# A change to a kernel

A Trainium2 kernel in raw Bass. Each change is traced through the code before it is run; then its result is given, and at the end why.

## The inputs

From the reference program:

~~~python
kernel_name = 'mk_decoder_postln_d2_seqx_r4_fa11b4'
~~~

The reference program's inputs, by name, type and shape:

~~~text
x: float32 [16, 256, 256]
ctx_512: float32 [16, 120, 128]
L0_attn_splat_centers: float32 [16, 16, 16]
L0_attn_splat_deltas: float32 [16, 16, 16]
L0_attn_splat_log_scales: float32 [16, 16]
L0_attn_splat_log_amplitudes: float32 [16, 16]
L0_attn_movement_scale: float32 []
L0_attn_temperature: float32 []
L0_attn_qkv_w: float32 [768, 256]
L0_attn_out_w: float32 [256, 256]
L0_xattn_Wq: float32 [256, 256]
L0_xattn_Wkv: float32 [512, 128]
L0_xattn_Wo: float32 [256, 256]
L0_ffn_router_w: float32 [256, 8]
L0_ffn_router_b: float32 [8]
L0_ffn_expert_w: float32 [8, 256, 256]
L0_ffn_expert_b: float32 [8, 256]
L1_attn_w_qkv: float32 [256, 768]
L1_attn_b_qkv: float32 [768]
L1_attn_w_out: float32 [256, 256]
L1_attn_b_out: float32 [256]
L1_xattn_ln1_g: float32 [256]
L1_xattn_ln1_b: float32 [256]
L1_xattn_ln2_g: float32 [256]
L1_xattn_ln2_b: float32 [256]
L1_xattn_a1_wq: float32 [16, 256, 32]
L1_xattn_a1_wk: float32 [16, 256, 32]
L1_xattn_a1_wv: float32 [16, 256, 32]
L1_xattn_a1_li1_w: float32 [512, 256]
L1_xattn_a1_li1_b: float32 [256]
L1_xattn_a1_lnx_g: float32 [256]
L1_xattn_a1_lnx_b: float32 [256]
L1_xattn_a1_lny_g: float32 [256]
L1_xattn_a1_lny_b: float32 [256]
L1_xattn_a1_ln3_g: float32 [256]
L1_xattn_a1_ln3_b: float32 [256]
L1_xattn_a1_li2_w: float32 [256, 1024]
L1_xattn_a1_li2_b: float32 [1024]
L1_xattn_a1_li3_w: float32 [1024, 256]
L1_xattn_a1_li3_b: float32 [256]
L1_xattn_a2_wq: float32 [16, 256, 32]
L1_xattn_a2_wk: float32 [16, 128, 32]
L1_xattn_a2_wv: float32 [16, 128, 32]
L1_xattn_a2_li1_w: float32 [512, 256]
L1_xattn_a2_li1_b: float32 [256]
L1_xattn_a2_lnx_g: float32 [256]
L1_xattn_a2_lnx_b: float32 [256]
L1_xattn_a2_lny_g: float32 [128]
L1_xattn_a2_lny_b: float32 [128]
L1_xattn_a2_ln3_g: float32 [256]
L1_xattn_a2_ln3_b: float32 [256]
L1_xattn_a2_li2_w: float32 [256, 1024]
L1_xattn_a2_li2_b: float32 [1024]
L1_xattn_a2_li3_w: float32 [1024, 256]
L1_xattn_a2_li3_b: float32 [256]
L1_ffn_expert_sel: float32 [16, 256]
L1_ffn_keys: float32 [16, 256, 64]
L1_ffn_values: float32 [16, 64, 256]
L1_ffn_route_scale: float32 [1]
~~~

## The kernel

This version passes the check below. Parts that the changes do not touch are left out, as marked.

~~~python
from contextlib import ExitStack
import concourse.bass as bass
from concourse import mybir
F32 = mybir.dt.float32
F16 = mybir.dt.float16
BF16 = mybir.dt.bfloat16
ALU = mybir.AluOpType
ACT = mybir.ActivationFunctionType
AX = mybir.AxisListType
P = 128
BATCH, TOK, DM, CTX_TOK, CTX_DIM = 16, 256, 256, 120, 128
LANES = 3
SETS = 2
HEADS = 16
NT = TOK // P
KT = DM // P
EPS = 1e-5
EXPERTS, TOP_EXPERTS, TOP_DIM, TOP_K = 8, 16, 64, 4
# ... lines 19 to 25 left out
W_SCALE = 64.0
P_LOG = 4.1588830833596715
PARTS = ((0, 0), (1, 0), (0, 1))
STAGING = 8
PAIR = 2
BROW, GROW = 32, 64
# ... lines 32 to 35 left out
    def __init__(self, name, dim, keys, scale, causal=False, keep_after=False, splat=False):
        self.name, self.dim, self.keys, self.scale = name, dim, keys, scale
        self.causal, self.keep_after, self.splat = causal, keep_after, splat
        self.tiles = HEADS * dim // P
# ... lines 40 to 61 left out
    def upcoming(self, engine, sem, n=1):
# ... lines 63 to 73 left out
def phase_order():
    phases, at, started = [], {}, 0
    for lane in LANE_ORDER:
# ... lines 77 to 79 left out
        phases.append((k, b, lane))
        at[lane] = k + 1, b
    return phases
LANE = {b: lane for _, b, lane in phase_order()}
PHASES = [(k, b) for k, b, _ in phase_order()]
PHASE = {kb: p for p, kb in enumerate(PHASES)}
NEXT = {b: min((n for n in LANE if n > b and LANE[n] == LANE[b]), default=None) for b in LANE}
ORDER = [(k, b, h) for k, b in PHASES for h in heads_of(ATTNS[k])]
# ... lines 88 to 112 left out
def places(k, b):
    if k > 0:
        first = PHASE[k - 1, b] + 1
        for stage, at in EARLY[k]:
            yield stage, first * TURNS_OF_PHASE + at
    last = PHASE[k, b] - 1 if k < TAIL else first + 1
    late = LATE_SOON[k] if k > 0 and last == first else LATE.get(k, LATE_OTHER)
    for stage, at in late:
        yield stage, last * TURNS_OF_PHASE + at
PLACE = {(chain, stage): at for chain in CHAINS for stage, at in places(*chain)}
FIRST_CHAIN = (0, PHASES[0][1])
def has_stage(engine, stage):
    if stage in VECTOR_ONLY:
        return engine == "vector"
    return stage != "ctx" or engine in ("vector", "gpsimd")
def timetable(engine):
    table = {}
    for (chain, stage), at in sorted(PLACE.items(), key=lambda item: (item[1], item[0][0][0])):
        if chain != FIRST_CHAIN and has_stage(engine, stage):
            table.setdefault(at, []).append(chain)
# ... lines 133 to 144 left out
def decoder(nc, io, out):
    with ExitStack() as ctx:
        def sb(name, shape, dt=F32):
            return ctx.enter_context(nc.sbuf_tensor(name, shape, dt))
        def semaphore(name):
            return ctx.enter_context(nc.semaphore(name))
        def pair(name, tiles, n, partitions=P):
            return sb(name, [partitions, 2, tiles, n], F16)
# ... lines 153 to 157 left out
        w_router = pair("w_router", KT, EXPERTS)
        w_exp = pair("w_exp", EXPERTS * KT, DM)
        b_exp = sb("b_exp", [EXPERTS, 2, DM], F16)
        w_qkv2 = pair("w_qkv2", KT, 3 * DM)
        w_o2 = pair("w_o2", KT, DM)
        bq2 = sb("bq2", [P, 6])
# ... lines 164 to 179 left out
        small = sb("spread_and_rows", [GROW + 2, HID // P, P], F16)
        spread = small[0:TOP_EXPERTS]
        b_rows = small[BROW:BROW + 5, 0:4].rearrange("p (a c) n -> p a (c n)", a=2)
        g_rows = small[GROW:GROW + 2, :].rearrange("p (a c) n -> p a (c n)", a=2)
        r_router = sb("r_router", [P, EXPERTS])
        r_route = sb("r_route", [P, 1])
        ident = sb("ident", [P, P])
        ident_h = sb("ident_h", [P, P], F16)
        mask_q = sb("mask_q", [P, TOK], BF16)
        mask_k = sb("mask_k", [P, P], BF16)
        block16 = sb("block16", [P, 8, 16])
        minus2c = sb("minus2c", [P, KT, P])
        parity = sb("parity", [P, 2])
        zero_one = sb("zero_one", [P, 33], F16)
        inv_var = sb("inv_var", [P, KT])
        w_bias = sb("w_bias", [P, KT])
        k_scale = sb("k_scale", [P, 2, KT])
        s_small = sb("s_small", [P, 16])
        minus_half = sb("minus_half", [P, 2 * NT])
        p_log = sb("p_log", [P, 1])
        pick_row = sb("pick_row", [GROW + 2, 2], F16)
        x = [sb(f"x{s}", [P, NT, DM]) for s in range(LANES)]
        xa = [sb(f"xa{s}", [P, NT, DM]) for s in range(LANES)]
        z = [sb(f"z{s}", [P, NT, DM]) for s in range(2)]
        cx = [sb(f"cx{s}", [P, CTX_DIM]) for s in range(LANES)]
        cxT = [t[:, 0:CTX_TOK] for t in cx]
# ... lines 206 to 212 left out
        cen, dlt = (raw[:, i, 0:4 * 16].rearrange("p (o t s) -> p o t s", o=2, t=KT) for i in range(2))
        o_tok = sb("o_tok", [P, NT, 512])
        p32 = sb("p32", [P, PBUF32, NT * TOK])
# ... lines 216 to 235 left out
        gmw = sb("gmw", [P, NT, EXPERTS])
# ... lines 237 to 242 left out
        w_ready = [semaphore("setup_loaded"), semaphore("rows_loaded")]
        w_count = [0] * 2
        staged = [semaphore(f"staged{b}") for b in range(STAGING)]
        high_made = semaphore("high_made")
        low_made = semaphore("low_made")
        s_const = semaphore("s_const")
        a_full, v_full, o_full = semaphore("a_full"), semaphore("v_full"), semaphore("o_full")
        a_done, v_done, o_done = semaphore("a_done"), semaphore("v_done"), semaphore("o_done")
        x_in = [semaphore(f"x{s}_in") for s in range(LANES)]
        c_in = [semaphore(f"c{s}_in") for s in range(LANES)]
# ... lines 253 to 259 left out
        z_ready = [semaphore(f"z_ready{s}") for s in range(LANES)]
# ... lines 261 to 264 left out
        nmax_ready = semaphore("nmax_ready")
        exps_ready = semaphore("exps_ready")
        best_ready, four_ready = semaphore("best_ready"), semaphore("four_ready")
        xa_ready = semaphore("xa_ready")
        dve_step = semaphore("dve_step")
        out_ready = semaphore("out_ready")
        out_done = [semaphore(f"out{s}_done") for s in range(2)]
        counts = Counts()
        one, sent, upcoming, bank_of = counts.one, counts.sent, counts.upcoming, counts.bank_of
        def load(e, i, dst, src):
            e.dma_start(dst, src).then_inc(w_ready[i], 16)
            w_count[i] += 16
        def rows(ap, kt):
# ... lines 278 to 286 stand in the diff
            tiles, n = src.shape[0] // P, src.shape[1]
            view = src.rearrange("(t p) n -> p t n", p=P)
            step_t, step_n = max(1, 512 // n), min(n, 512)
            for t in range(0, tiles, step_t):
                nt = min(step_t, tiles - t)
                for c in range(0, n, step_n):
                    m = min(step_n, n - c)
                    chunks.append((w[:, :, first + t:first + t + nt, c:c + m], view[:, t:t + nt, c:c + m], nt, m))
        for w, name in ((w_qkv0, "qkv0"), (w_o0, "o0"), (w_q1, "q1"), (w_kv1, "kv1"), (w_o1, "o1"),
                        (w_router, "router")):
            add_weight(w, io[name])
        for n in range(EXPERTS):
            add_weight(w_exp, io["expert_w"][n], n * KT)
        for w, name in ((w_qkv2, "qkv2"), (w_o2, "o2")):
            add_weight(w, io[name])
        for a in range(2):
            for w, name in ((w_aq, f"wq{a}"), (w_ak, f"wk{a}"), (w_av, f"wv{a}"), (w_li1, f"li1_{a}"),
                            (w_li2, f"li2_{a}"), (w_li3, f"li3_{a}")):
                add_weight(w[a], io[name])
        for w, name in ((w_sel, "sel"), (w_keys, "keys"), (w_vals, "values")):
            add_weight(w, io[name])
# ... lines 308 to 338 stand in the diff
            def _(e):
                g = nc.gpsimd
                made = [0]
                def step(instruction):
                    made[0] += 1
                    instruction.then_inc(s_const, 1)
                    e.wait_ge(s_const, made[0])
                for t in (ident, ident_h, mask_k, mask_q):
                    step(g.memset(t[:], 0.0))
                for t in (block16[:], spread, minus_half[:], zero_one[:]):
                    step(g.memset(t, 1.0))
                for t in (ident, ident_h):
                    step(g.affine_select(out=t[:, :], in_=t[:, :], compare_op=ALU.not_equal, fill=1.0,
# ... lines 352 to 356 left out
                step(g.affine_select(out=block16[:, :, :], in_=block16[:, :, :], compare_op=ALU.is_ge, fill=0.0,
                                     base=0, pattern=[[-16, 8], [0, 16]], channel_multiplier=1))
                step(g.affine_select(out=block16[:, :, :], in_=block16[:, :, :], compare_op=ALU.is_ge, fill=0.0,
# ... lines 360 to 366 left out
                step(g.memset(minus_half[:, :], -0.5))
                step(g.memset(p_log[:, :], P_LOG))
                for part in range(2):
                    for s in range(SETS):
                        step(g.memset(val[s][:, part, :, 32:33], 1.0 - part))
                step(g.memset(lg[:, :, 8:16], LOW))
                step(g.memset(lgv[:, :, :], LOW))
                step(g.memset(pe16[:, :, 16:24], -1.0))
                step(g.memset(pv[:, :, :], -1.0))
                step(g.memset(gm[:, :, :], 0.0))
            n_const = len("ident ident_h mask_k mask_q".split()) + 4 + 2 + 6
            s_act = semaphore("s_act")
# ... lines 379 to 389 stand in the diff
            def _(e):
                v = nc.vector
                made = [0]
                def step(instruction):
# ... lines 394 to 438 stand in the diff
        with nc.Block() as block:
            freed, ready, raw_order, low_banks, high = {}, {}, [], [], {}
            def moved(*what):
                return freed[what]
            def was_split(*what):
                return ready[what]
            def has_high(*what):
                return high.get(what, freed[what])
            def low_made_of(g):
                on_pool = low_on_pool(g)
                return pp_ready if on_pool else ps_ready, sum(low_on_pool(m) == on_pool for m in range(g + 1))
            def loads_of(b):
                return sum(LANE[n] == LANE[b] for n in range(b + 1))
# ... lines 452 to 454 left out
            def _(e):
# ... lines 456 to 458 left out
                def slot(which, *what, by="act"):
# ... lines 460 to 464 left out
                    taken.append(({"act": a_done, "dve": d_done, "v": v_done}[by], times[by]))
                    freed[what] = taken[-1]
                    if by == "dve":
                        ready[what] = taken[-1]
                        low_banks.append((len(taken) - 1) % RING)
                        high[what] = high_ready, len(low_banks)
                    return (ring_a if which == "a" else ring_v)[(len(taken) - 1) % RING]
                def to_raw(*what):
                    times["split"] += 1
                    ready[what] = split_done, times["split"]
                    raw_order.append(what)
                def product_of_banks(o, stationary, moving, halves, start):
                    for half, split_half in enumerate(halves):
# ... lines 478 to 494 left out
                def stream(ps, times):
                    for _ in range(times):
                        mm(ps[:, :], ident_h[:, :], w_exp[:, 0, 0:2, :].rearrange("p t n -> p (t n)"),
# ... lines 498 to 518 left out
                def feature_major(ws, col, tiles, src, n_in, n_tok, *what, by="act", low=None):
                    if by == "act":
                        to_raw(*what)
                        if tiles == 4:
# ... lines 523 to 525 left out
                    for m in range(0, tiles, 2):
# ... lines 527 to 535 left out
                def token_major(ws, col, cols, src, n_in, tiles, which, *what, k0=0, bias=None, by="act", low=None, halves=None):
                    ps = slot(which, *what, by=by)
                    for i, (t0, n) in enumerate(tiles):
                        o = ps[0:n, i * cols:(i + 1) * cols]
                        if bias is not None:
                            for part in range(2):
                                mm(o, ident_h[BROW:BROW + 5, BROW + bias:BROW + bias + 1].broadcast_to([5, n]), b_rows[:, part, :],
                                   start=part == 0, stop=False)
                        if halves is not None:
                            last = product_of_banks(o, lambda xp, m: src[:, xp, m, t0:t0 + n],
                                                    lambda wp, m: ws[:, wp, k0 + m, col:col + cols],
                                                    halves if i == 0 else (None, None), bias is None)
                            continue
                        last = product(o, lambda xp, m: src[:, xp, m, t0:t0 + n],
                                       lambda wp, m: ws[:, wp, k0 + m, col:col + cols], n_in,
# ... lines 551 to 560 left out
                def row_scores(pair):
# ... lines 562 to 567 left out
                    banks.append(slot("v", "max", pair[1]))
# ... lines 569 to 576 left out
                    if a.causal:
                        for ps in banks:
                            for c in (0, P):
                                mm(ps[:, c:c + P], ident_h[:, :], mask_q[:, c:c + P], start=False, stop=False)
                            mm(ps[:, TOK + P:2 * TOK], ident_h[:, :], mask_q[:, 0:P], start=False, stop=True
                               ).then_inc(v_full, one(v_full))
                def exact_scores(pair):
                    k, b, _ = ORDER[pair[0]]
# ... lines 585 to 587 left out
                    for j, (k0, n) in enumerate(a.key_tiles):
# ... lines 589 to 596 left out
                    for g, ps in zip(pair, banks):
                        h = ORDER[g][2]
                        rows = ps[0:n, :].rearrange("p (j c) -> p j c", j=NT)
                        if a.causal:
                            blocks = rows[:, :, 0:P]
                            mm(blocks, ident_h[:, :], mask_k[:, :].rearrange("p (a n) -> p a n", a=1
                                                                             ).broadcast_to([P, NT, P]),
                               start=False, stop=False)
                        for i in range(NT):
# ... lines 606 to 610 left out
                            moving = ident_h[:, :]
                            if a.causal and i == 0:
                                pass
                            else:
                                moving = moving.rearrange("p (a n) -> p a n", a=1).broadcast_to([P, times, P])
                            last = mm(o, negm[:, h * NT + i:h * NT + i + 1].broadcast_to([P, n]), moving,
                                      start=False, stop=i == NT - 1)
                        last.then_inc(a_full, one(a_full))
                def weighted_values(g):
                    k, b, h = ORDER[g]
                    a, s = ATTNS[k], PHASE[k, b] % SETS
                    D = a.dim
# ... lines 623 to 697 left out
                def between_attentions(k, b):
# ... lines 699 to 759 left out
                    if k == 0:
                        e.wait_ge(x_in[s], 16 * loads_of(b))
# ... lines 762 to 818 left out
            def _(e):
# ... lines 820 to 871 left out
                def value_tiles(a, s):
                    cols = HEADS * a.dim
# ... lines 874 to 878 left out
                def exponentials(g):
# ... lines 880 to 885 left out
                    cols = TOK * len(a.key_tiles) - (P if a.causal else 0)
                    act(p32[0:n, g % PBUF32, 0:cols], ps[0:n, 0:cols], ACT.Exp, bias=p_log[0:n, :], scale=a.scale)
                    act(prob[0:n, 0, g % PBUF, 0:cols], ps[0:n, 0:cols], ACT.Exp, bias=p_log[0:n, :],
                        scale=a.scale).then_inc(a_done, one(a_done))
                def hidden_layer(k, name, function, bias=None):
                    for part in range(2):
                        at = next_half()
                        for m in range(0, 4, 2):
                            e.wait_ge(a_full, upcoming(e, a_full))
                            ps = ring_a[bank_of(e, a_full)]
                            if bias is None:
                                last = act(raw[:, at + m:at + m + 2, :], ps[:, :].rearrange("p (t n) -> p t n", t=2),
                                           function, scale=1 / W_SCALE)
# ... lines 899 to 906 left out
                def between_attentions(k, b):
                    s = PHASE[k, b] % SETS if k < TAIL else None
                    if k > 0:
                        a = ATTNS[k - 1]
                        if a.causal:
# ... lines 912 to 914 left out
                            to_features(ps, oT, at, scaled(None, bq2[:, 4:6])).then_inc(a_done, one(a_done))
# ... lines 916 to 944 left out
                    if k == 5:
# ... lines 946 to 948 left out
                        act(ex[:, :, :], ring_a[bank_of(e, a_full)][:, 0:NT * TOP_EXPERTS].rearrange(
                            "p (t n) -> p t n", t=NT), ACT.Exp, scale=-1 / W_SCALE).then_inc(a_done, one(a_done))
# ... lines 951 to 960 left out
                    else:
# ... lines 962 to 970 left out
                        if i == 1:
                            e.wait_ge(a_full, upcoming(e, a_full))
                            ps = ring_a[bank_of(e, a_full)]
                            for dst in (yT[:, 0, 0, 0:CTX_TOK], raw[:, at + 2, 0:CTX_TOK]):
                                last = act(dst, ps[:, 0:CTX_TOK], ACT.Identity, bias=by[i][:, 0:1],
                                           scale=gy[i][:, 0:1])
# ... lines 977 to 1018 left out
            def _(e):
                v = nc.vector
                moves = [0]
                def flat(t):
                    return t[:, :, :].rearrange("p t f -> p (t f)")
                norms = [0]
                def norm_begin(src, n=P, nt=NT, twice=False):
# ... lines 1026 to 1034 left out
                    if twice:
                        v.tensor_scalar(veps[i][0:n, nt:2 * nt], mv[i][0:n, 0:nt, 1], 1.0 + EPS, EPS * EPS,
                                        ALU.mult, ALU.add).then_inc(dve_step, one(dve_step))
# ... lines 1038 to 1040 left out
                def norm_end(number, src, dst, ready=dve_step, n=P, nt=NT):
                    i = (number - 1) % 2
                    e.wait_ge(rstd_ready, number)
                    for t in range(nt):
                        v.tensor_scalar(dst[0:n, t, :], src[0:n, t, :], mv[i][0:n, t, 0:1], rstd[i][0:n, t:t + 1],
                                        ALU.subtract, ALU.mult).then_inc(ready, one(ready))
                    e.wait_ge(ready, sent(ready))
                def norm_end_with_gain(number, src, dst, c=0):
# ... lines 1049 to 1053 left out
                    for t in range(NT):
                        v.scalar_tensor_tensor(dst[:, t, :], src[:, t, :], mv[i][:, t, 0:1], rows[:, 0:DM],
                                               ALU.subtract, ALU.mult).then_inc(dve_step, one(dve_step))
                    for t in range(NT):
                        e.wait_ge(dve_step, begun + 1 + t)
                        signal = dve_step if t < NT - 1 else v_done
                        v.scalar_tensor_tensor(dst[:, t, :], dst[:, t, :], rstd[i][:, c + t:c + t + 1], rows[:, DM:2 * DM],
                                               ALU.mult, ALU.add).then_inc(signal, one(signal))
# ... lines 1062 to 1065 left out
                def split(src, high, low, scale=None):
# ... lines 1067 to 1070 left out
                    v.tensor_scalar(high, src, scale, None, ALU.mult).then_inc(dve_step, one(dve_step))
# ... lines 1072 to 1119 left out
                def split_values(a, k, b):
                    s = PHASE[k, b] % SETS
                    cols = HEADS * a.dim
# ... lines 1123 to 1130 left out
                def row_maxima(g):
                    k, b, h = ORDER[g]
                    e.wait_ge(v_full, upcoming(e, v_full))
                    v.tensor_reduce(
                        negm[:, h * NT:(h + 1) * NT],
                        ring_v[bank_of(e, v_full)][:, :].rearrange("p (t n) -> p t n", t=NT)[:, :, 0:ATTNS[k].keys],
                        AX.X, ALU.max, negate=True).then_inc(v_done, one(v_done))
                def low_exponentials(g):
# ... lines 1139 to 1141 left out
                    cols = TOK * len(a.key_tiles) - (P if a.causal else 0)
                    low_part(prob[0:rows, 1, g % PBUF, 0:cols], p32[0:rows, g % PBUF32, 0:cols],
                             prob[0:rows, 0, g % PBUF, 0:cols]).then_inc(ps_ready, one(ps_ready))
                def normalise(g):
# ... lines 1146 to 1154 left out
                    v.reciprocal(recip[:, :, 0:n], o[:, :, :, D]).then_inc(dve_step, one(dve_step))
                    e.wait_ge(dve_step, sent(dve_step))
                    dst = o_tok[:, :, first * D:(h + 1) * D].rearrange("p t (h d) -> p t h d", d=D)
# ... lines 1158 to 1160 left out
                def add_bank(dst, other, scale=1 / W_SCALE):
                    e.wait_ge(v_full, upcoming(e, v_full))
                    ps = ring_v[bank_of(e, v_full)][:, :].rearrange("p (t n) -> p t n", t=NT)
                    v.scalar_tensor_tensor(dst[:, :, :], ps, scale, other[:, :, :],
                                           ALU.mult, ALU.add).then_inc(v_done, one(v_done))
                    e.wait_ge(v_done, sent(v_done))
                def hidden_layer(name, k, b, hidT, dst, gated=False):
                    for part in range(2):
# ... lines 1169 to 1172 left out
                        for m in (0, 2):
                            e.wait_ge(*moved(name + str(part), k, b, m))
                            tiles = raw[:, at + m:at + m + 2, :]
# ... lines 1176 to 1185 left out
                def choose_best():
                    e.wait_ge(v_full, upcoming(e, v_full))
                    v.scalar_tensor_tensor(
# ... lines 1189 to 1191 left out
                        ALU.mult, ALU.add).then_inc(v_done, one(v_done))
                    e.wait_ge(v_done, sent(v_done))
                    for t in range(NT):
                        v.max(top8[:, t], lg[:, t, 0:EXPERTS]).then_inc(dve_step, one(dve_step))
                    e.wait_ge(dve_step, sent(dve_step))
                    v.tensor_copy(lgv[:, :, 0:1], top8[:, :, 0:1]).then_inc(dve_step, one(dve_step))
                    v.tensor_scalar(nmax[:, :], top8[:, :, 0], -1.0, None, ALU.mult).then_inc(nmax_ready, one(nmax_ready))
# ... lines 1199 to 1202 left out
                    v.tensor_scalar(gm[:, :, 0:EXPERTS], mr[:, :, 0:EXPERTS], MARK, None, ALU.is_equal).then_inc(dve_step, one(dve_step))
                    e.wait_ge(exps_ready, upcoming(e, exps_ready))
                    v.reciprocal(gate[:, :], esum[:, :]).then_inc(dve_step, one(dve_step))
                    e.wait_ge(dve_step, sent(dve_step))
                    for t in range(NT):
                        v.tensor_scalar(gm[:, t, 0:EXPERTS], gm[:, t, 0:EXPERTS], gate[:, t:t + 1],
                                        None, ALU.mult).then_inc(dve_step, one(dve_step))
# ... lines 1210 to 1214 left out
                def choose_four(k, b):
                    e.wait_ge(*moved("sel", k, b))
                    v.tensor_scalar(ex[:, :, :], ex[:, :, :], 1.0, None, ALU.add).then_inc(dve_step, one(dve_step))
                    e.wait_ge(dve_step, sent(dve_step))
                    v.reciprocal(pe16[:, :, 0:16], ex[:, :, :]).then_inc(dve_step, one(dve_step))
# ... lines 1220 to 1224 left out
                    v.tensor_reduce(gate[:, :], top8[:, :, 0:TOP_K], AX.X, ALU.add).then_inc(dve_step, one(dve_step))
# ... lines 1226 to 1230 left out
                    v.reciprocal(gate[:, :], gate[:, :]).then_inc(dve_step, one(dve_step))
                    e.wait_ge(dve_step, sent(dve_step))
                    v.tensor_scalar(gate[:, :], gate[:, :], r_route[:, 0:1], None, ALU.mult).then_inc(dve_step, one(dve_step))
                    v.scalar_tensor_tensor(gm[:, :, :], mr[:, :, 0:16], 2.0, pe16[:, :, 0:16],
                                           ALU.is_equal, ALU.mult).then_inc(dve_step, one(dve_step))
# ... lines 1236 to 1245 left out
                def between_attentions(k, b):
                    s = LANE[b]
                    zk = None if k < 3 else z[z_of(k, b)]
                    if k > 0:
# ... lines 1250 to 1266 left out
                        else:
                            wait_sent(k, b)
                            add_bank(xs, xa[s])
# ... lines 1270 to 1273 left out
                        if k == 3:
                            norm_end_with_gain(number, x[s], xa[s], NT)
                            norm_end(number, x[s], x[s])
                            number = norm_begin(xa[s])
                            yield
                            wait_sent(k, b)
                            norm_end(number, xa[s], zk, z_ready[s])
                            yield
                    if k == 2:
# ... lines 1283 to 1286 left out
                        for n in range(EXPERTS):
# ... lines 1288 to 1293 left out
                            for t in range(NT):
                                signal = dve_step if t < NT - 1 else v_done
                                v.scalar_tensor_tensor(x[s][:, t, :], ps[:, t * DM:(t + 1) * DM],
                                                       gmw[:, t, n:n + 1], x[s][:, t, :],
                                                       ALU.mult, ALU.add).then_inc(signal, one(signal))
# ... lines 1299 to 1304 left out
                    if k == 4:
                        e.wait_ge(c_in[s], 16 * 2 * loads_of(b))
# ... lines 1307 to 1311 left out
                    if k >= 4:
# ... lines 1313 to 1316 left out
                        yield from hidden_layer("hidden", k, b, hidT, xa[s])
                        if k == 4:
                            number = norm_begin(xa[s])
                            yield
                            norm_end_with_gain(number, xa[s], xa[s])
                            number = norm_begin(xa[s])
                            yield
                            norm_end(number, xa[s], zk, z_ready[s])
                            yield
                        else:
                            v.tensor_tensor(flat(zk), flat(x[s]), flat(xa[s]), ALU.add).then_inc(x_free, one(x_free))
# ... lines 1328 to 1348 left out
                    if k == 1:
                        e.wait_ge(c_in[s], 16 * (2 * loads_of(b) - 1))
                        split(cxT[s], yT[:, 0, 0, 0:CTX_TOK], yT[:, 1, 0, 0:CTX_TOK]
# ... lines 1352 to 1363 left out
                    for what in ("q", "k"):
                        if a.splat:
                            at = next_half(what + "_raw", k, b)
                            v.tensor_tensor(raw[:, at + KT:at + 2 * KT, :], raw[:, at:at + 2, :],
                                            raw[:, at:at + 2, :], ALU.mult).then_inc(split_done, one(split_done))
# ... lines 1369 to 1377 left out
                for _ in between[FIRST_CHAIN]:
# ... lines 1379 to 1395 left out
            def _(e):
                g = nc.gpsimd
                def root(n=P, nt=NT, twice=False):
                    e.wait_ge(var_ready, upcoming(e, var_ready))
                    i = sent(rstd_ready) % 2
                    cols = 2 * nt if twice else nt
                    g.tensor_tensor(rstd[i][0:n, 0:cols], veps[i][0:n, 0:cols],
                                    minus_half[0:n, 0:cols], ALU.pow).then_inc(rstd_ready, one(rstd_ready))
                def low_exponentials(m):
# ... lines 1405 to 1407 left out
                    cols = TOK * len(a.key_tiles) - (P if a.causal else 0)
                    g.tensor_tensor(prob[0:n, 1, m % PBUF, 0:cols], p32[0:n, m % PBUF32, 0:cols],
                                    prob[0:n, 0, m % PBUF, 0:cols], ALU.subtract).then_inc(pp_ready, one(pp_ready))
# ... lines 1411 to 1420 left out
                def between_attentions(k, b):
                    s = LANE[b]
# ... lines 1423 to 1437 left out
                    if k >= 4:
                        g.tensor_tensor(xa[s][:, :, :], xa[s][:, :, :], xs,
                                        ALU.add).then_inc(xa_ready, one(xa_ready))
# ... lines 1441 to 1457 left out
                for _ in between[FIRST_CHAIN]:
# ... lines 1459 to 1470 left out
            def _(e):
                def fetch(dst, src, sem):
                    e.dma_start(dst, src).then_inc(sem, 16)
                def rows_of(t, b):
                    return t[b].rearrange("(t p) f -> p t f", p=P)
                def fetch_x(b, last=None):
                    if last is not None:
                        e.wait_ge(*moved("x", last))
                    fetch(x[LANE[b]][:, :, :], rows_of(io["x"], b), x_in[LANE[b]])
                def fetch_ctx_t(b, last=None):
                    if last is not None:
                        e.wait_ge(*moved("yT", 4, last))
                    fetch(cxT[LANE[b]], io["ctx_t"][b], c_in[LANE[b]])
                def fetch_ctx(b):
                    e.wait_ge(*was_split("xT", 1, b))
                    fetch(cx[LANE[b]][0:CTX_TOK, :], io["ctx"][b], c_in[LANE[b]])
                def send(b):
# ... lines 1488 to 1497 stand in the diff
                    if (k, stage) == (TAIL, "h2") and following is not None:
                        fetch_x(following, b)
                    if (k, stage) == (TAIL, "r3"):
                        send(b)
                    if (k, stage) == (1, "xT"):
                        fetch_ctx(b)
                    if (k, stage) == (4, "xT") and following is not None:
                        fetch_ctx_t(following, b)
                for s in range(2):
                    e.wait_ge(out_done[s], 16 * sum(z_of(TAIL, b) == s for b in range(BATCH)))
def laid_out(i):
    import numpy as np
# ... lines 1510 to 1514 left out
    d = {
        "x": np_("x"),
        "ctx": np_("ctx_512"),
        "ctx_t": np_("ctx_512").transpose(0, 2, 1),
        "centers": np_("L0_attn_splat_centers").reshape(DM, 16),
        "centers_t": np_("L0_attn_splat_centers").transpose(0, 2, 1).reshape(DM, 16),
        "deltas": np_("L0_attn_splat_deltas").reshape(DM, 16),
        "deltas_t": np_("L0_attn_splat_deltas").transpose(0, 2, 1).reshape(DM, 16),
        "log_scales": np_("L0_attn_splat_log_scales").reshape(-1),
        "log_amps": np_("L0_attn_splat_log_amplitudes").reshape(-1),
        "movement": np_("L0_attn_movement_scale").reshape(1),
        "temperature": np_("L0_attn_temperature").reshape(1),
# ... lines 1527 to 1532 left out
        "router_b": np_("L0_ffn_router_b"),
        "expert_w": np_("L0_ffn_expert_w"),
        "expert_b": np_("L0_ffn_expert_b"),
        "qkv2": np_("L1_attn_w_qkv"),
        "bqkv2": np_("L1_attn_b_qkv"),
# ... lines 1538 to 1542 left out
        "route": np_("L1_ffn_route_scale"),
    }
    for a in range(2):
        pre = f"L1_xattn_a{a + 1}_"
        d[f"ln_g{a}"] = np_(f"L1_xattn_ln{a + 1}_g")
        d[f"ln_b{a}"] = np_(f"L1_xattn_ln{a + 1}_b")
        for w in ("wq", "wk", "wv"):
            d[f"{w}{a}"] = per_head(pre + w)
        for w in ("li1", "li2", "li3"):
            d[f"{w}_{a}"] = np_(f"{pre}{w}_w")
# ... lines 1553 to 1556 left out
    for name in ["log_scales", "log_amps", "bqkv2"] + [
# ... lines 1558 to 1560 left out
def kernel(**inputs):
# ... lines 1562 to 1567 left out
    io = {name: nc.dram_tensor(f"in_{name}", a.shape, _mybir.dt.from_np(a.dtype), kind="ExternalInput").ap()
          for name, a in data.items()}
    out = nc.dram_tensor("out_0", (BATCH, TOK, DM), _mybir.dt.float32, kind="ExternalOutput").ap()
    decoder(nc, io, out)
    r = _run(nc, [arrays], core_ids=[0])
    return r.results[0]["out_0"]
~~~

## The check

Each version is built for the chip and then run in the instruction-level simulator with its race detector on. The run must end, and the outputs must be finite and agree with the reference within bounds. A version can fail by a data race, a semaphore race, a deadlock, NaN or inf, wrong values, a read of memory that it has not written, or a refusal by the build. The simulator fills memory that was never written with NaN and refuses most reads of bytes that still belong to an earlier tile.

## Change 1, to the kernel above

~~~diff
--- before.py
+++ after.py
@@ -278,9 +278,10 @@
             return ap.rearrange("(t p) n -> p t n", p=P) if kt > 1 else ap
         def spread_row(ap):
             return ap.rearrange("(a n) -> a n", a=1).broadcast_to([P, ap.shape[0]])
-        buffers = x + xa + z
+        def place_of(n):
+            return (n - len(chunks)) % STAGING
         def staging(n, tiles, cols):
-            flat = buffers[n % STAGING][:, :, :].rearrange("p a b -> p (a b)")
+            flat = (x + xa + z)[place_of(n)][:, :, :].rearrange("p a b -> p (a b)")
             return flat[:, 0:tiles * cols].rearrange("p (a b) -> p a b", b=cols)
         chunks = []
         def add_weight(w, src, first=0):
@@ -308,31 +309,49 @@
         with nc.Block() as block:
             @block.sync
             def _(e):
-                load(e, 0, cen[:, 0], io["centers"].rearrange("(t p) d -> p t d", p=P))
-                load(e, 0, cen[:, 1], io["centers_t"].rearrange("(t p) d -> p t d", p=P))
-                load(e, 0, dlt[:, 0], io["deltas"].rearrange("(t p) d -> p t d", p=P))
-                load(e, 0, dlt[:, 1], io["deltas_t"].rearrange("(t p) d -> p t d", p=P))
-                load(e, 0, s_small[:, 0:2], io["log_scales"])
-                load(e, 0, s_small[:, 2:4], io["log_amps"])
-                load(e, 0, s_small[:, 4:5], spread_row(io["movement"]))
-                load(e, 0, s_small[:, 5:6], spread_row(io["temperature"]))
-                load(e, 0, p32[0:EXPERTS, 1, 0:DM], io["expert_b"])
-                load(e, 1, r_router[:, :], spread_row(io["router_b"]))
-                load(e, 1, bq2[:, :], io["bqkv2"])
+                def stage(n):
+                    _, src, tiles, cols = chunks[n]
+                    if n >= STAGING:
+                        e.wait_ge(low_made, n + 1 - STAGING)
+                    e.dma_start(staging(n, tiles, cols), src).then_inc(staged[place_of(n)], 16)
+                needed = [
+                    (cen[:, 0], io["centers"].rearrange("(t p) d -> p t d", p=P)),
+                    (cen[:, 1], io["centers_t"].rearrange("(t p) d -> p t d", p=P)),
+                    (dlt[:, 0], io["deltas"].rearrange("(t p) d -> p t d", p=P)),
+                    (dlt[:, 1], io["deltas_t"].rearrange("(t p) d -> p t d", p=P)),
+                    (s_small[:, 0:2], io["log_scales"]),
+                    (s_small[:, 2:4], io["log_amps"]),
+                    (s_small[:, 4:5], spread_row(io["movement"])),
+                    (s_small[:, 5:6], spread_row(io["temperature"])),
+                    (p32[0:EXPERTS, 1, 0:DM], io["expert_b"])]
                 for r, name in enumerate(("bo2", "li1_b0", "li1_b1", "li3_b0", "li3_b1")):
-                    load(e, 0, p32[BROW + r:BROW + r + 1, 0, 0:DM], io[name].rearrange("(a n) -> a n", a=1))
-                load(e, 1, r_route[:, :], spread_row(io["route"]))
+                    needed.append((p32[BROW + r:BROW + r + 1, 0, 0:DM], io[name].rearrange("(a n) -> a n", a=1)))
+                for a in range(2):
+                    for c, name in enumerate(("ln_g", "ln_b")):
+                        needed.append((p32[GROW + a:GROW + a + 1, 0, c * DM:(c + 1) * DM],
+                                       io[f"{name}{a}"].rearrange("(a n) -> a n", a=1)))
+                needed_later = [(r_router[:, :], spread_row(io["router_b"])), (bq2[:, :], io["bqkv2"]),
+                                (r_route[:, :], spread_row(io["route"]))]
                 for a in range(2):
                     for dst, src in ((gx, "lnx_g"), (bx, "lnx_b"), (gy, "lny_g"), (by, "lny_b"),
                                      (g3, "ln3_g"), (b3, "ln3_b"), (b_li2, "li2_b")):
-                        load(e, 1, dst[a][:, :], io[f"{src}{a}"])
-                    for c, name in enumerate(("ln_g", "ln_b")):
-                        load(e, 0, p32[GROW + a:GROW + a + 1, 0, c * DM:(c + 1) * DM],
-                             io[f"{name}{a}"].rearrange("(a n) -> a n", a=1))
-                for n, (_, src, tiles, cols) in enumerate(chunks):
-                    if n >= STAGING:
-                        e.wait_ge(low_made, n + 1 - STAGING)
-                    e.dma_start(staging(n, tiles, cols), src).then_inc(staged[n % STAGING], 16)
+                        needed_later.append((dst[a][:, :], io[f"{src}{a}"]))
+                for n in range(STAGING):
+                    stage(n)
+                for dst, src in needed:
+                    load(e, 0, dst, src)
+                for n in range(STAGING, len(chunks)):
+                    stage(n)
+                    if needed_later and n % 2 == 0:
+                        load(e, 1, *needed_later.pop(0))
+                for dst, src in needed_later:
+                    load(e, 1, dst, src)
+                for b in range(LANES):
+                    e.wait_ge(low_made, len(chunks) - STAGING + LANE[b] + 1)
+                    e.dma_start(x[LANE[b]][:, :, :], io["x"][b].rearrange("(t p) f -> p t f", p=P)).then_inc(
+                        x_in[LANE[b]], 16)
+                for b in range(LANES):
+                    e.dma_start(cxT[LANE[b]], io["ctx_t"][b]).then_inc(c_in[LANE[b]], 16)
                 e.wait_ge(w_ready[0], w_count[0])
                 e.wait_ge(w_ready[1], w_count[1])
             @block.gpsimd
@@ -379,11 +398,13 @@
             s_dv = semaphore("s_dv")
             @block.scalar
             def _(e):
-                e.wait_ge(w_ready[0], w_count[0])
-                nc.scalar.activation(s_small[:, 6:10], s_small[:, 0:4], ACT.Exp).then_inc(s_act, 1)
-                nc.scalar.activation(s_small[:, 10:11], s_small[:, 4:5], ACT.Exp, scale=-1.0).then_inc(s_act, 1)
                 for n, (parts, _, tiles, cols) in enumerate(chunks):
-                    e.wait_ge(staged[n % STAGING], 16 * (n // STAGING + 1))
+                    if n == STAGING:
+                        e.wait_ge(w_ready[0], w_count[0])
+                        nc.scalar.activation(s_small[:, 6:10], s_small[:, 0:4], ACT.Exp).then_inc(s_act, 1)
+                        nc.scalar.activation(s_small[:, 10:11], s_small[:, 4:5], ACT.Exp, scale=-1.0
+                                             ).then_inc(s_act, 1)
+                    e.wait_ge(staged[place_of(n)], 16 * (n // STAGING + 1))
                     nc.scalar.activation(parts[:, 0], staging(n, tiles, cols), ACT.Copy, scale=W_SCALE
                                          ).then_inc(high_made, 1)
             @block.vector
@@ -394,45 +415,48 @@
                     made[0] += 1
                     instruction.then_inc(s_dv, 1)
                     e.wait_ge(s_dv, made[0])
-                e.wait_ge(s_const, n_const)
-                e.wait_ge(w_ready[0], w_count[0])
-                e.wait_ge(s_act, 2)
-                step(v.tensor_scalar(s_small[:, 6:8], s_small[:, 6:8], 0.01, 2.0, ALU.max, ALU.min))
-                step(v.tensor_scalar(s_small[:, 8:10], s_small[:, 8:10], 1e-6, 10.0, ALU.max, ALU.min))
-                step(v.tensor_tensor(s_small[:, 6:8], s_small[:, 6:8], s_small[:, 6:8], ALU.mult))
-                step(v.tensor_scalar(s_small[:, 6:8], s_small[:, 6:8], 1e-8, None, ALU.add))
-                step(v.reciprocal(s_small[:, 6:8], s_small[:, 6:8]))
-                step(v.tensor_scalar(inv_var[:, :], s_small[:, 6:8], -0.5, None, ALU.mult))
-                step(v.tensor_scalar(s_small[:, 10:11], s_small[:, 10:11], 1.0, None, ALU.add))
-                step(v.reciprocal(s_small[:, 10:11], s_small[:, 10:11]))
-                step(v.tensor_scalar(dlt[:, :, :, :], dlt[:, :, :, :], s_small[:, 10:11], 0.2, ALU.mult, ALU.mult))
-                step(v.tensor_tensor(cen[:, :, :, :], cen[:, :, :, :], dlt[:, :, :, :], ALU.add))
-                step(v.tensor_tensor(dlt[:, 0], cen[:, 0], cen[:, 0], ALU.mult))
-                step(v.tensor_reduce(w_bias[:, :], dlt[:, 0], AX.X, ALU.add))
-                step(v.tensor_tensor(w_bias[:, :], w_bias[:, :], inv_var[:, :], ALU.mult))
-                step(v.tensor_scalar(s_small[:, 5:6], s_small[:, 5:6], 0.1, 10.0, ALU.max, ALU.min))
-                step(v.reciprocal(s_small[:, 5:6], s_small[:, 5:6]))
-                step(v.tensor_scalar(s_small[:, 8:10], s_small[:, 8:10], s_small[:, 5:6], None, ALU.mult))
-                for o in range(2):
-                    step(v.tensor_reduce(parity[:, o:o + 1], block16[:, o::2, 0], AX.X, ALU.add))
-                    step(v.tensor_scalar(k_scale[:, o], s_small[:, 8:10], parity[:, o:o + 1], None, ALU.mult))
-                step(v.tensor_scalar(cen[:, 1], cen[:, 1], -2.0, None, ALU.mult))
-                for t in range(KT):
-                    step(v.tensor_tensor(minus2c[:, t].rearrange("p (h s) -> p h s", s=16), block16[:, :, :],
-                                         cen[:, 1, t:t + 1, :].broadcast_to([P, 8, 16]), ALU.mult))
-                step(v.tensor_scalar(b_rows[:, 0, :], p32[BROW:BROW + 5, 0, 0:DM], W_SCALE, None, ALU.mult))
-                step(v.scalar_tensor_tensor(b_rows[:, 1, :], p32[BROW:BROW + 5, 0, 0:DM], W_SCALE, b_rows[:, 0, :],
-                                            ALU.mult, ALU.subtract))
-                step(v.tensor_scalar(pick_row[GROW:GROW + 2, :], ident_h[GROW:GROW + 2, GROW:GROW + 2], 1 / W_SCALE, None,
-                                     ALU.mult))
-                step(v.tensor_scalar(g_rows[:, 0, :], p32[GROW:GROW + 2, 0, :], W_SCALE, None, ALU.mult))
-                step(v.scalar_tensor_tensor(g_rows[:, 1, :], p32[GROW:GROW + 2, 0, :], W_SCALE, g_rows[:, 0, :],
-                                            ALU.mult, ALU.subtract))
-                step(v.tensor_scalar(b_exp[:, 0, :], p32[0:EXPERTS, 1, 0:DM], W_SCALE, None, ALU.mult))
-                step(v.scalar_tensor_tensor(b_exp[:, 1, :], p32[0:EXPERTS, 1, 0:DM], W_SCALE, b_exp[:, 0, :],
-                                            ALU.mult, ALU.subtract))
+                def constants():
+                    e.wait_ge(s_const, n_const)
+                    e.wait_ge(w_ready[0], w_count[0])
+                    e.wait_ge(s_act, 2)
+                    step(v.tensor_scalar(s_small[:, 6:8], s_small[:, 6:8], 0.01, 2.0, ALU.max, ALU.min))
+                    step(v.tensor_scalar(s_small[:, 8:10], s_small[:, 8:10], 1e-6, 10.0, ALU.max, ALU.min))
+                    step(v.tensor_tensor(s_small[:, 6:8], s_small[:, 6:8], s_small[:, 6:8], ALU.mult))
+                    step(v.tensor_scalar(s_small[:, 6:8], s_small[:, 6:8], 1e-8, None, ALU.add))
+                    step(v.reciprocal(s_small[:, 6:8], s_small[:, 6:8]))
+                    step(v.tensor_scalar(inv_var[:, :], s_small[:, 6:8], -0.5, None, ALU.mult))
+                    step(v.tensor_scalar(s_small[:, 10:11], s_small[:, 10:11], 1.0, None, ALU.add))
+                    step(v.reciprocal(s_small[:, 10:11], s_small[:, 10:11]))
+                    step(v.tensor_scalar(dlt[:, :, :, :], dlt[:, :, :, :], s_small[:, 10:11], 0.2, ALU.mult, ALU.mult))
+                    step(v.tensor_tensor(cen[:, :, :, :], cen[:, :, :, :], dlt[:, :, :, :], ALU.add))
+                    step(v.tensor_tensor(dlt[:, 0], cen[:, 0], cen[:, 0], ALU.mult))
+                    step(v.tensor_reduce(w_bias[:, :], dlt[:, 0], AX.X, ALU.add))
+                    step(v.tensor_tensor(w_bias[:, :], w_bias[:, :], inv_var[:, :], ALU.mult))
+                    step(v.tensor_scalar(s_small[:, 5:6], s_small[:, 5:6], 0.1, 10.0, ALU.max, ALU.min))
+                    step(v.reciprocal(s_small[:, 5:6], s_small[:, 5:6]))
+                    step(v.tensor_scalar(s_small[:, 8:10], s_small[:, 8:10], s_small[:, 5:6], None, ALU.mult))
+                    for o in range(2):
+                        step(v.tensor_reduce(parity[:, o:o + 1], block16[:, o::2, 0], AX.X, ALU.add))
+                        step(v.tensor_scalar(k_scale[:, o], s_small[:, 8:10], parity[:, o:o + 1], None, ALU.mult))
+                    step(v.tensor_scalar(cen[:, 1], cen[:, 1], -2.0, None, ALU.mult))
+                    for t in range(KT):
+                        step(v.tensor_tensor(minus2c[:, t].rearrange("p (h s) -> p h s", s=16), block16[:, :, :],
+                                             cen[:, 1, t:t + 1, :].broadcast_to([P, 8, 16]), ALU.mult))
+                    step(v.tensor_scalar(b_rows[:, 0, :], p32[BROW:BROW + 5, 0, 0:DM], W_SCALE, None, ALU.mult))
+                    step(v.scalar_tensor_tensor(b_rows[:, 1, :], p32[BROW:BROW + 5, 0, 0:DM], W_SCALE, b_rows[:, 0, :],
+                                                ALU.mult, ALU.subtract))
+                    step(v.tensor_scalar(pick_row[GROW:GROW + 2, :], ident_h[GROW:GROW + 2, GROW:GROW + 2], 1 / W_SCALE, None,
+                                         ALU.mult))
+                    step(v.tensor_scalar(g_rows[:, 0, :], p32[GROW:GROW + 2, 0, :], W_SCALE, None, ALU.mult))
+                    step(v.scalar_tensor_tensor(g_rows[:, 1, :], p32[GROW:GROW + 2, 0, :], W_SCALE, g_rows[:, 0, :],
+                                                ALU.mult, ALU.subtract))
+                    step(v.tensor_scalar(b_exp[:, 0, :], p32[0:EXPERTS, 1, 0:DM], W_SCALE, None, ALU.mult))
+                    step(v.scalar_tensor_tensor(b_exp[:, 1, :], p32[0:EXPERTS, 1, 0:DM], W_SCALE, b_exp[:, 0, :],
+                                                ALU.mult, ALU.subtract))
                 for n, (parts, _, tiles, cols) in enumerate(chunks):
-                    e.wait_ge(staged[n % STAGING], 16 * (n // STAGING + 1))
+                    if n == STAGING:
+                        constants()
+                    e.wait_ge(staged[place_of(n)], 16 * (n // STAGING + 1))
                     e.wait_ge(high_made, n + 1)
                     v.scalar_tensor_tensor(parts[:, 1], staging(n, tiles, cols), W_SCALE, parts[:, 0],
                                            ALU.mult, ALU.subtract).then_inc(low_made, 1)
@@ -1488,10 +1512,6 @@
                     e.wait_ge(*moved("out", b))
                     s = z_of(TAIL, b)
                     e.dma_start(rows_of(out, b), z[s][:, :, :]).then_inc(out_done[s], 16)
-                for b in range(LANES):
-                    fetch_x(b)
-                for b in range(LANES):
-                    fetch_ctx_t(b)
                 for (chain, stage), _ in sorted(PLACE.items(), key=lambda item: item[1]):
                     k, b = chain
                     following = NEXT[b]
~~~

### Trace

1. Hunks in order.
   - Hunk 1 (278): `buffers` is removed. `place_of(n) = (n - len(chunks)) % STAGING` is added, and `staging` indexes `(x + xa + z)` with it.
   - Hunk 2 (308, sync): the first eight chunks load first, then the `needed` loads on `w_ready[0]`, then the other chunks with `needed_later` loads on `w_ready[1]` in between. Three x loads on `x_in` and three `cxT` loads on `c_in` follow.
   - Hunk 3 (379, scalar): the `w_ready[0]` wait and the two Exp activations move to n == 8. The staged index becomes `place_of(n)`.
   - Hunk 4 (394, vector): the constants become `constants()`, called at n == 8. Same index change.
   - Hunk 5 (1488, sync, main block): the initial `fetch_x` and `fetch_ctx_t` loops are removed.

2. Index and count. Does `16 * (n // STAGING + 1)` still fit `staged[place_of(n)]`? Chunks sharing a place differ by multiples of 8 whatever the shift is. Take len = L. n = 0 has place (-L) % 8 and is the first there, so 16. n = 8 has the same place and is the second, so 32. n = 13 shares its place with n = 5 only, so 32. For n = L-1 the place is 7 and the earlier users number (L-1)//8. The formula matches for every L. `chunks` is filled before any call of `place_of`, because the block functions come after the `add_weight` calls, so the length is final. The list x + xa + z holds 3 + 3 + 2 = 8 tiles of [128, 2, 256], 512 columns each, as before.

3. Reuse of a staging buffer. `stage(n)` for n >= 8 waits `low_made >= n - 7`, which says chunk n-8 has had its low part made. Chunk n-8 has the same place. The vector instruction for it follows `e.wait_ge(high_made, n + 1)`, so scalar's read of the buffer is finished too. For n = 8: low_made 1, chunk 0 released. For n = L-1: low_made L-8, chunk L-9 released. A second DMA on the same `staged` semaphore is issued only after the earlier 16 were consumed by scalar and vector, so two DMAs in flight never fill one count.

4. Could the new order lock up? Sync issues chunks 0..7 with no wait, then all of `needed` with no wait. Scalar does chunks 0..7 needing only `staged`. Vector does 0..7, needing `staged` and `high_made` 1..8, so low_made reaches 8. Sync meets its first wait at n = 8 (low_made 1). At n = 8 scalar waits `w_ready[0]`, whose loads were all issued ahead of that wait. Vector waits `s_const`, `w_ready[0]` and `s_act >= 2`; scalar does both activations before its own staged wait. While vector is in `constants()`, sync can run up to chunk 15 (low_made 8) and then waits for chunk 8's low part at n = 16. Nothing in the constants depends on chunk 16. The printed gpsimd steps wait only on `s_const`. Lines 352 to 356 and 360 to 366 are left out. No cycle.

5. Would `w_count` be read too early? Scalar and vector use `w_count[0]` at n == 8 in functions defined after the sync function, as the old code did. The count is 16 * (9 + 5 + 4) = 288 for semaphore 0, which is the same set of loads as before: four center/delta loads, four into s_small, expert_b, five rows, four gain rows. `needed_later` is 3 + 14 = 17 loads, 272 on semaphore 1. Those not popped go out in the final loop. Each load is issued exactly once, and both totals are waited in full by sync at the end of the block.

6. Constants moved behind eight low parts. Which waits did chunks 0..7 lose? Vector used to have passed `s_const`, `w_ready[0]` and `s_act` before any chunk. Its chunk instruction reads the staging tile and `parts[:, 0]` and writes `parts[:, 1]`. The first covers both with `staged` and `high_made`; neither is a constant. For the printed gpsimd memsets (ident, masks, block16, spread, minus_half, zero_one, p_log, val, lg, lgv, pe16, pv, gm) the question is whether one shares bytes with w_qkv0, w_o0, w_q1, w_kv1 or w_o1. The declarations in 153 to 157 and 164 to 179 are left out. The printed weights, such as w_router, have their own `pair` tensors. Scalar was already unordered with gpsimd when it wrote the high halves of the same tensors, so an overlap there would not be new.

7. s_small inside scalar: the Exp reads 0:4 and writes 6:10; the other reads 4:5 and writes 10:11. The regions are disjoint. Both follow the full `w_ready[0]`. Vector's rewrite of 6:11 follows `s_act >= 2`. The raw tile holding cen and dlt and the p32 rows are written only by DMAs in `needed`, read after the same wait. Every operand is the old one, so legality is unchanged.

8. Early x loads. Does the x DMA hit a staging tile in use? x[lane] is place `lane`. Its last chunk n satisfies (n - L) % 8 = lane with the largest n < L: n = L - 8 + lane. For lane 0 that is L-8, for lane 2 it is L-6. The wait is `low_made >= L - 8 + LANE[b] + 1`, so lane 0 asks L-7 and lane 2 asks L-5, exactly the count after that chunk's low part. Scalar's read is covered through high_made as in step 3. With the old `n % STAGING` mapping the count would be wrong; the shift in `place_of` makes it right. No later chunk returns to places 0..2. The maximum asked is L-5, which is reached. xa and z are not loaded.

9. The x DMA may still be in flight when the first block ends. Is it read without a wait? PE waits `e.wait_ge(x_in[s], 16 * loads_of(b))`, 16 for the first batch of a lane. That semaphore gets the same single increment as before. Readers after the PE had to wait in the old code too, since the old DMA was issued inside the second block with no more ordering. The later `fetch_x(following, b)` still waits `moved("x", last)`.

10. cxT loads: are those tiles busy during setup? Staging uses x, xa, z only, and no printed setup instruction names cx. The first reader waits `c_in[s]` at 16 * (2*1 - 1) = 16. `fetch_ctx` overwrites cx only after `was_split("xT", 1, b)`, giving 32 for k == 4. The removed loops had no waits, since `last` was None, so no wait vanishes. `range(LANES)` with LANE[b] hits the same tiles as the removed loops. A load on both sides would double the counts, but hunk 5 removes the old ones.

11. Weighing. Counts, places and release values agree for any L, the queue order has no cycle, and no semaphore gets extra increments. The riskiest new access is the x DMA into a tile that staged a weight; `e.wait_ge(low_made, len(chunks) - STAGING + LANE[b] + 1)` closes it. What remains is an alias in undisclosed declarations. The forecast is a pass.

Verdict before the run: it passes the check (chance of passing: 91 in 100).

### Result

The version passed the check. It also gave the right result on a Trainium2 chip.

## Why change 1 passed

A near version failed with a data race:

~~~text
RaceCondition: Single-core race (core 0)
WRITE(x1) without proper synchronization with prior op READ(x1) which is Activation instruction #57, but this WRITE is only synchronized with Activation instructions through #56. The current op is SDMA packets on HWDGE queue of SP (qSPDynamicHW) engines 0,1,2,3,4,5,6,7,8,9,10,11,12,13,14,15 (#96 on engine 0).
Prior Instruction I-392 : ACT Activation wait:S[staged1]>=112 out=[dt.float16@w_keys_set+512:[[4096, 128], [1, 512]]] in=[dt.float32@x1_set:[[512, 128], [1, 512]], 0, 64, 0] func=ActivationFunctionType.Copy  update:S[high_made]++1
[cut]
~~~

From that version to this one:

~~~diff
--- before.py
+++ after.py
@@ -348,5 +348,5 @@
                     load(e, 1, dst, src)
                 for b in range(LANES):
-                    e.wait_ge(low_made, len(chunks) - STAGING + b + 1)
+                    e.wait_ge(low_made, len(chunks) - STAGING + LANE[b] + 1)
                     e.dma_start(x[LANE[b]][:, :, :], io["x"][b].rearrange("(t p) f -> p t f", p=P)).then_inc(
                         x_in[LANE[b]], 16)
~~~

The easiest break is the early x load into a tile that still stages a weight. `place_of(n)` puts the last eight chunks at places 0 to 7, so with L chunks tile `x[l]` last holds chunk L-8+l. That chunk's low part brings `low_made` to L-8+l+1, and vector makes it only after `e.wait_ge(high_made, n + 1)`, so scalar's read is over too. The wait uses `LANE[b]`, the same index as the written tile `x[LANE[b]]`.

The near version waited with `b` and wrote `x[LANE[b]]`. Its message shows the x1 write ordered after Activation instructions only through #56, while #57, I-392, still reads x1 as the source of a `w_keys` chunk. A bound one short fits b = 0 with `LANE[0]` = 1 (likely; the lane order is left out): the wait asked L-7, while x1's chunk L-7 needs L-6. The deciding rule comes from the code: a staging tile is free once its own last chunk's low part is counted. The message confirms the failure when the count names another place.

The trace in hindsight. The forecast was right. Step 8 decided it: it matched the tile index and the count through `LANE[b]`, with L-7 for lane 0 and L-5 for lane 2, which recount correctly. One detail in step 2 is false: "n = 13 shares its place with n = 5 only". Chunks 21, 29 and so on share it too; 5 is only the sole earlier user, so the value 32 stands. Step 7 is false where it says that the tile of cen and dlt is written only by DMAs in `needed`: `constants()` also rewrites dlt and cen on the vector engine, but after the `w_ready[0]` wait and in order through `step`, so its conclusion stands. Steps 4 and 6 left doubts about unprinted Pool lines and declarations; the simulator pass finds no deadlock or race there, and the chip run gave the right result.

To carry over. When a load is moved up into a tile that earlier served as staging, check that the awaited count is computed from the same index as the tile written, here `LANE[b]` and not the loop variable, and that it covers that tile's last reader.
